# A change to a kernel

A Trainium2 kernel in raw Bass. Each change is traced through the code before it is run; then its result is given, and at the end why.

## The inputs

From the reference program:

~~~python
kernel_name = 'mk_perceiver_d1_seqx_r4_9ce5fa'
~~~

The reference program's inputs, by name, type and shape:

~~~text
x: float32 [2, 256, 256]
ctx_1024: float32 [2, 4096, 256]
L0_xattn_Wq: float32 [256, 1024]
L0_xattn_bq: float32 [1024]
L0_xattn_Wk: float32 [256, 1024]
L0_xattn_bk: float32 [1024]
L0_xattn_Wv: float32 [256, 1024]
L0_xattn_bv: float32 [1024]
L0_xattn_Wo: float32 [1024, 256]
L0_xattn_bo: float32 [256]
L0_attn_W_q: float32 [256, 256]
L0_attn_W_k: float32 [256, 256]
L0_attn_W_v: float32 [256, 256]
L0_attn_W_o: float32 [256, 256]
L0_attn_W_down_kv: float32 [256, 64]
L0_attn_W_up_k: float32 [64, 256]
L0_attn_W_up_v: float32 [64, 256]
L0_ffn_w_gate: float32 [704, 256]
L0_ffn_w_up: float32 [704, 256]
L0_ffn_w_down: float32 [256, 704]
~~~

## The kernel

This version passes the check below. Parts that the changes do not touch are left out, as marked.

~~~python
from contextlib import ExitStack
import concourse.bass as bass
from concourse import mybir
ALU = mybir.AluOpType
ACT = mybir.ActivationFunctionType
AX = mybir.AxisListType
F32 = mybir.dt.float32
F32R = mybir.dt.float32r
P = 128
class Tail:
    def __init__(self, st, nc, ctxT_hi, ctxT_lo, D, DL, F, S, B, H):
        KT, QT, FT = D // P, S // P, (F + P - 1) // P
        room = 2 * ctxT_hi.shape[1] * ctxT_hi.shape[2]
        def take(name, shape):
# ... lines 15 to 19 left out
            return st.enter_context(nc.sbuf_tensor(name, [P] + shape, F32))
# ... lines 21 to 23 left out
        self.win = take("ff_win", [2, FT, D])
# ... lines 25 to 30 left out
        self.kT, self.v, self.qT = take("sa_kT", [KT, B * S]), take("sa_v", [B * QT, D]), take("sa_qT", [KT, B * S])
# ... lines 32 to 36 left out
        sem = lambda name: st.enter_context(nc.semaphore(name))
# ... lines 38 to 40 left out
        self.decay_ok, self.kv_ok = sem("sa_decay_ok"), sem("sa_kv_ok")
        self.kvT_ps, self.kvT_ok, self.wc_ps, self.wc_ok = (sem(n) for n in ("sa_kvT_ps", "sa_kvT_ok", "sa_wc_ps",
                                                                              "sa_wc_ok"))
def perceiver_layer(nc, x, ctx, Wq, bq, Wk, bk, Wv, bv, Wo, bo, W_q, W_k, W_v, W_o, W_down_kv, W_up_k, W_up_v, w_gate,
                    w_up, w_down, out):
    B, S, D = x.shape
    DL, F = W_down_kv.shape[1], w_gate.shape[0]
    CTX = ctx.shape[1]
    KT = D // P
    HD = 64
    H = Wq.shape[1] // HD
    QT = S // P
    CH = 1024
    NCH = CTX // CH
    PIECE = 512
    NP = CTX // PIECE
    GH = 4
    GD = GH * HD
# ... lines 59 to 62 left out
    LEAD = 4
    KPP = PIECE // P
    TB = CH // (2 * P)
    KRING = 2
    VRING = 7
    ORING = 5
    PRING = 3
    SCALE = float(HD) ** -0.5
    EPS = 1e-5
    FIRST = 4
# ... lines 73 to 90 left out
    with ExitStack() as st:
        def sem(name):
            return st.enter_context(nc.semaphore(name))
        ident = st.enter_context(nc.sbuf_tensor("ident", [P, P], F32))
        y = st.enter_context(nc.sbuf_tensor("y", [P, R, D], F32))
        with nc.sbuf_tensor("ctxT_hi", [P, KT, CTX], F32R) as ctxT_hi, nc.sbuf_tensor("ctxT_lo", [P, KT, CTX], F32R) as ctxT_lo:
            pass
        tail = Tail(st, nc, ctxT_hi, ctxT_lo, D, DL, F, S, B, H)
        own = ExitStack()
        def ps(name, shape):
            return own.enter_context(nc.psum_tensor(name, shape, F32))
        def tile(name, shape, dt=F32):
            return own.enter_context(nc.sbuf_tensor(name, shape, dt))
        psS = ps("psS", [P, QT, CH])
        psT = ps("psT", [P, 2, 512])
        psO = ps("psO", [P, 512])
        psW = ps("psW", [P, 512])
        kT = tile("kT", [P, KRING, 2, 2, PIECE], F32R)
# ... lines 109 to 112 left out
        prob = tile("prob", [P, 3, CH])
        pT_hi = tile("pT_hi", [P, PRING, 512], F32R)
        pT_lo = tile("pT_lo", [P, PRING, 512], F32R)
        oT = tile("oT", [P, GH // 2, ORING, S])
        olow = tile("olow", [HD, S])
        wraw = tile("wraw", [P, 2, KT, GD])
        wo = tile("wo", [P, 2, D])
        wk_s = tile("wk_s", [P, 2, KT, GD], F32R)
        wv_s = tile("wv_s", [P, 2, KT, GD], F32R)
        wq_s = tile("wq_s", [P, 2, KT, GD], F32R)
        qraw = tile("qraw", [P, 2, S])
        q_hi = tile("q_hi", [P, 2, 2, S], F32R)
        q_lo = tile("q_lo", [P, 2, 2, S], F32R)
        xnT_hi = tile("xnT_hi", [P, KT, B * S], F32R)
        xnT_lo = tile("xnT_lo", [P, KT, B * S], F32R)
# ... lines 128 to 137 left out
        oweighed = tile("oweighed", [P, NCH, 2 * HD])
        on = tile("on", [P, QT, GD])
        o2T = oweighed[:, :, :].rearrange("p (t c) d -> p t (c d)", t=2)
        bkT = tile("bkT", [P, H // 2])
        bvT = tile("bvT", [P, H // 2])
        bqT = tile("bqT", [P, H // 2])
# ... lines 144 to 147 left out
        s_bn = tile("sa_bn", [P, 6])
        s_mv = tile("sa_mv", [P, R, 2])
        lv, lw, lt, lr = (tile(f"sa_l{i}", [P, R]) for i in range(4))
        s_eps = tile("sa_eps", [P, 1])
# ... lines 152 to 159 stand in the diff
                  oweighed[:, :, :].rearrange("p a d -> p (a d)")]
        s_x, s_bias = sem("s_x"), sem("s_bias")
        staged = [sem(f"staged{i}") for i in range(FIRST)]
        cst_in = sem("cst_in")
        raw_k, raw_v, raw_q, wo_in = sem("raw_k"), sem("raw_v"), sem("raw_q"), sem("wo_in")
        ident_ok, const_ok, bq8_ok = sem("ident_ok"), sem("const_ok"), sem("bq8_ok")
        ln_step, sd_ok, xn_ok, xnT_ps, xnT_h, xnT_l = (sem(f"ln{i}") for i in range(6))
        prep_ps, prep_h, prep_l = sem("prep_ps"), sem("prep_h"), sem("prep_l")
        k_ps, kraw_ok, khi_ok, k_split = sem("k_ps"), sem("kraw_ok"), sem("khi_ok"), sem("k_split")
# ... lines 169 to 174 stand in the diff
            sem(i) for i in ("negM_ok", "dif_ok", "edif_ok", "le_ok", "L_ok", "rL_ok", "wts_ok"))
        post_ps, comb = sem("post_ps"), sem("comb")
        o2_ps, o2_ok, y_ps, y_ok = sem("o2_ps"), sem("o2_ok"), sem("y_ps"), sem("y_ok")
        olow_ok = sem("olow_ok")
        bo_in, bo_ok, part = sem("bo_in"), sem("bo_ok"), sem("part")
        def wait(eng, s, val):
            if val > 0:
                eng.wait_ge(s, val)
# ... lines 183 to 190 left out
        def unit_at(u):
            piece = u // KT % NP
            return u % KT, slice(piece * PIECE, (piece + 1) * PIECE)
        def visit_first(n):
# ... lines 195 to 206 stand in the diff
        def late(name, shape):
            return st.enter_context(nc.sbuf_tensor(name, [P] + shape, F32))
        def kept(name, tiles, taken):
            size = 0
# ... lines 211 to 220 left out
        sw, wc, wu, hm, decay, win, wdn = tail.w, tail.wc, tail.wu[0:DL, :, :], tail.hm[:, :], tail.decay[:, :, :], tail.win, tail.wdn
        w_in, wg_in, wu_in, wd_in, masks = tail.w_in, tail.wg_in, tail.wu_in, tail.wd_in, tail.masks
        decay_ok, wc_ok = tail.decay_ok, tail.wc_ok
        s_xnT, latT, s_kT, s_v, s_qT, s_t = tail.xnT, tail.latT[0:DL, :], tail.kT, tail.v, tail.qT, tail.t
# ... lines 225 to 252 left out
        wq, wp, wt_ps, wt_ok = sem("ff_wq"), sem("ff_wp"), sem("ff_wt_ps"), sem("ff_wt_ok")
        fstat_ok, root, fxn_ok = sem("ff_stat"), sem("ff_root"), sem("ff_xnok")
        guess_ok = sem("ff_guess")
        first_v, first_p, chain, fsd_ok = (sem(n) for n in ("ff_first_v", "ff_first_p", "ff_chain", "ff_sdok"))
        xt_ps, xt_ok = sem("ff_xt_ps"), sem("ff_xt_ok")
        gate_ps, up_ps, eg_ok, gu_free = sem("ff_gate"), sem("ff_up"), sem("ff_eg"), sem("ff_gufree")
        hT_more = sem("ff_hTmore")
        hT_ps, hT_ok, d_ps, res_ok, stored = (sem(n) for n in ("ff_hTps", "ff_hTok", "ff_dps", "ff_res", "ff_out"))
        eps_ok = sem("sa_eps_ok")
        x1_ok, stat_ok, lguess, lroot, sxn_ok = (sem(f"sa_{i}") for i in ("x1", "stat", "lguess", "lroot", "xnok"))
        proj_ps, proj_ok = sem("sa_proj_ps"), sem("sa_proj_ok")
        qm_ok, qm_more, top_ok, ninth = sem("sa_qm_ok"), sem("sa_qm_more"), sem("sa_top_ok"), sem("ff_ninth")
        ss_ok, smax_ok, sexp_ok = sem("sa_s_ok"), sem("sa_max"), sem("sa_exp")
        st_ok, pT_ok, sav_ok = sem("sa_t"), sem("sa_pTok"), sem("sa_av")
        rl_ok, on_ok, turned, oT_ok, out_ps = (sem(n) for n in ("sa_rlok", "sa_on", "sa_turned", "sa_oTok", "sa_out_ps"))
# ... lines 268 to 305 left out
        @block.sync
        def _(sp):
            rows = lambda w, g: w.rearrange("(t p) n -> p t n", p=P)[:, :, cols(g)]
            def load_k(g):
# ... lines 310 to 324 stand in the diff
                if u > KT * FIRST:
                    wait(sp, prep_ps, u)
                if b == 1 and piece == 0:
# ... lines 328 to 343 stand in the diff
                    load_q(g + 1)
                    load_v(g + 1)
                if g == 0:
                    load_piece(0, 5)
                    load_piece(0, 6)
                    load_k(1)
                    load_piece(0, 7)
                    wait(sp, prep_ps, KT * NP)
                    sp.dma_start(cst[:, 0, :], bo.rearrange("(o n) -> o n", o=1).to_broadcast([P, D]))\
                        .then_inc(bo_in, 16)
                elif g == GP // 2 - 1:
                    for piece in range(3):
                        load_piece(1, piece)
                    load_k(g + 1)
                    for piece in range(3, 6):
                        load_piece(1, piece)
                elif g + 1 < GP:
                    load_k(g + 1)
# ... lines 362 to 365 left out
            wait(sp, k_ps, N)
            wait(sp, v_ps, N)
            for i, a in ((0, W_k), (1, W_v)):
                sp.dma_start(tail.w[:, i, :, :], a.rearrange("(t p) n -> p t n", p=P)).then_inc(tail.w_in[i], 16)
            sp.dma_start(tail.wd[:, :, :], W_down_kv.rearrange("(t p) n -> p t n", p=P)).then_inc(tail.w_in[4], 16)
            for i, a in ((2, W_q), (3, W_o)):
                sp.dma_start(tail.w[:, i, :, :], a.rearrange("(t p) n -> p t n", p=P)).then_inc(tail.w_in[i], 16)
            full = F // P * P
            sp.dma_start(tail.wu[0:DL, 0, :], W_up_k).then_inc(tail.w_in[5], 16)
            sp.dma_start(tail.wu[0:DL, 1, :], W_up_v).then_inc(tail.w_in[6], 16)
            wait(sp, tail.zero_ok, 1)
            for i, a, done in ((0, w_gate, tail.wg_in), (1, w_up, tail.wu_in)):
                sp.dma_start(tail.win[:, i, 0:F // P, :], a[0:full, :].rearrange("(j p) d -> p j d", p=P))\
                    .then_inc(done, 16)
                sp.dma_start(tail.win[0:F - full, i, F // P, :], a[full:F, :]).then_inc(done, 16)
            sp.dma_start(tail.wdn[:, :, :], w_down.rearrange("(t p) f -> p t f", p=P)).then_inc(tail.wd_in, 16)
            for r in range(R):
                sp.wait_ge(res_ok, r + 1)
                sp.dma_start(out.rearrange("b (t p) d -> p (b t) d", p=P)[:, r, :], res[:, r, :]).then_inc(stored, 16)
            sp.wait_ge(stored, 16 * R)
        @block.gpsimd
        def _(pool):
            pool.memset(ident[:, :], 0.0).then_inc(const_ok, 1)
            pool.memset(epst[:, :], EPS / SCALE ** 2).then_inc(const_ok, 1)
            pool.memset(s_eps[:, :], EPS).then_inc(eps_ok, 1)
            pool.wait_ge(const_ok, 2)
# ... lines 392 to 407 stand in the diff
                    wait(pool, q_ok, n + 1)
                    pool.tensor_copy(q_hi[other, 1, p, :], qraw[own, p, :]).then_inc(q_ok, 1)
                wait(pool, q_ok, n + 3)
                pool.tensor_tensor(q_lo[:, 0, p, :], qraw[:, p, :], q_hi[:, 0, p, :].bitcast(F32), ALU.subtract)\
                    .then_inc(q_ok, 1)
                for half in range(2):
                    own, other = slice(HD * half, HD * half + HD), slice(HD - HD * half, 2 * HD - HD * half)
                    wait(pool, q_ok, n + 4)
                    pool.tensor_tensor(q_lo[other, 1, p, :], qraw[own, p, :], q_hi[own, 0, p, :].bitcast(F32),
# ... lines 417 to 433 stand in the diff
                    old = m - VRING
                    wait(pool, av_ok, 4 * (old // GH * GH + GH - 1) + old % GH + 1)
                heads = vraw[:, :].rearrange("p (k h d) -> p k h d", k=2, h=GH)
                pool.tensor_copy(v[:, m % VRING, :, :, 0, :], heads).then_inc(v_hi, 1)
                wait(pool, v_hi, m + 1)
                pool.tensor_tensor(v[:, m % VRING, :, :, 1, :], heads, v[:, m % VRING, :, :, 0, :].bitcast(F32),
                                   ALU.subtract).then_inc(v_lo, 1)
                wait(pool, v_lo, m + 1)
            def newton(variance, minus_half, trial, inverse, done, base):
                pool.tensor_scalar(minus_half, variance, -0.5, None, ALU.mult).then_inc(done, 1)
                pool.tensor_scalar(inverse, inverse, GUESS, None, ALU.mult).then_inc(done, 1)
                for i in range(3):
# ... lines 446 to 450 left out
                    pool.tensor_scalar(trial, trial, 1.5, None, ALU.add).then_inc(done, 1)
                    pool.wait_ge(done, base + 5 + 4 * i)
                    pool.tensor_tensor(inverse, inverse, trial, ALU.mult).then_inc(done, 1)
            def input_norm(b):
                rows = slice(QT * b, QT * b + QT)
                pool.wait_ge(lguess, 2 * b + 2)
                newton(lv[:, rows], lw[:, rows], lt[:, rows], lr[:, rows], lroot, ROOT_OPS * b)
                pool.wait_ge(lroot, ROOT_OPS * (b + 1))
                for r in range(QT * b, QT * b + QT):
# ... lines 460 to 471 stand in the diff
                g, k = n // STEPS, n % STEPS
                if g + 1 < GP:
                    if k == 4:
                        wait(pool, q_ps, 2 * (g + 1))
                        split_w(g + 1, 1, wq_s, raw_q, wq_ok)
                    if k in (13, 15):
                        split_q(g + 1, (k - 13) // 2)
                    if k == STEPS - LEAD - 1:
                        wait(pool, k_ps, n + LEAD + 1)
                        split_w(g + 1, 1, wk_s, raw_k, wk_ok)
                        wait(pool, v_ps, n + LEAD + 1)
                        split_w(g + 1, 0, wv_s, raw_v, wv_ok)
                if n == FIRST + KT * FIRST:
                    wait(pool, bo_in, 16)
                    wait(pool, xn_ok, B * QT)
                    pool.tensor_tensor(y[:, :, :], y[:, :, :], cst[:, 0, :].unsqueeze(1).to_broadcast([P, B * QT, D]),
                                       ALU.add).then_inc(bo_ok, 1)
                if n == N - 7:
                    input_norm(0)
                split_piece(n + LEAD)
                split_v(n + LEAD)
# ... lines 493 to 502 left out
            wait(pool, k_ps, N)
            wait(pool, v_ps, N)
            pool.memset(tail.win[:, :, tail.win.shape[2] - 1, :], 0.0).then_inc(tail.zero_ok, 1)
# ... lines 506 to 516 left out
            pool.tensor_tensor(tail.w[:, 0, :, :], tail.w[:, 0, :, :], tail.w[:, 1, :, :], ALU.add).then_inc(tail.kv_ok, 1)
# ... lines 518 to 522 left out
            for c in range(CHUNKS):
# ... lines 524 to 533 left out
                pool.tensor_tensor(a, a, m, ALU.add).then_inc(wp, 1)
                pool.wait_ge(wp, 4 * c + 2)
                pool.tensor_tensor(a, a, m, ALU.subtract).then_inc(wp, 1)
# ... lines 537 to 548 left out
            pool.tensor_tensor(a, a, m, ALU.add).then_inc(first_p, 1)
            pool.wait_ge(first_p, 2)
            pool.tensor_tensor(a, a, m, ALU.subtract).then_inc(first_p, 1)
# ... lines 552 to 558 left out
                                   wamax[:, i, 0:nb].unsqueeze(2).to_broadcast([P, nb, BLOCK]), ALU.mult).then_inc(ninth, 1)
        @block.tensor
        def _(pe):
            mm = pe.matmul
# ... lines 563 to 571 stand in the diff
                        for half in range(2):
                            rows = slice(HD * half, HD * half + HD)
                            last = mm(psS[:, qt, half * PIECE:(half + 1) * PIECE], q[rows, (h + half) % 2, h // 2, qt * P:(qt + 1) * P],
                                      kT[rows, n // 2 % KRING, h % 2, part, :], start=(i == 0), stop=(i == 2))
                    last.then_inc(s_ok, 1)
            def turn(n, t):
# ... lines 578 to 580 left out
                for k in range(2):
                    for qt in range(QT):
                        last = pe.transpose(psT[:, t % 2, k * S + qt * P:k * S + qt * P + P],
                                            prob[:, prob_slot(n, qt), (2 * t + k) * P:(2 * t + k + 1) * P],
                                            ident[:, :])
                last.then_inc(t_ok, 1)
            def values(n, t):
# ... lines 588 to 592 left out
                if h == 0:
                    wait(pe, v_lo, unit + 1)
# ... lines 595 to 601 left out
            def project_k(m, dst):
                g, c, i = place(m)
                if m % STEPS == 0:
                    wait(pe, wk_ok, 2 * g + 2)
                piece = 2 * c + i % 2
                for j, (a, x_) in enumerate(((0, ctxT_hi), (1, ctxT_hi), (0, ctxT_lo))):
                    for kt in range(KT):
                        last = mm(dst, wk_s[:, a, kt, i // 2 * P:(i // 2 + 1) * P],
                                  x_[:, kt, piece * PIECE:(piece + 1) * PIECE],
                                  start=(j == 0 and kt == 0), stop=(j == 2 and kt == KT - 1))
                last.then_inc(k_ps, 1)
            def project_v(m, dst):
                g, c, i = place(m)
                if m % STEPS == 0:
                    wait(pe, wv_ok, 2 * g + 2)
                for k in range(2):
                    keys = slice((c * 8 + 2 * i + k) * P, (c * 8 + 2 * i + k + 1) * P)
                    for j, (a, x_) in enumerate(((0, ctxT_hi), (1, ctxT_hi), (0, ctxT_lo))):
                        for kt in range(KT):
                            last = mm(dst[:, k * GD:(k + 1) * GD], x_[:, kt, keys], wv_s[:, a, kt, :],
                                      start=(j == 0 and kt == 0), stop=(j == 2 and kt == KT - 1))
                last.then_inc(v_ps, 1)
            def project_q(g, p, dst):
                wait(pe, wq_ok, 2 * g + 2)
                b = g // QUADS
                for j, (a, x_) in enumerate(((0, xnT_hi), (1, xnT_hi), (0, xnT_lo))):
                    for kt in range(KT):
                        last = mm(dst, wq_s[:, a, kt, p * P:(p + 1) * P], x_[:, kt, b * S:(b + 1) * S],
                                  start=(j == 0 and kt == 0), stop=(j == 2 and kt == KT - 1))
                last.then_inc(q_ps, 1)
            def turn_ctx(u, src, dst):
                for k in range(KPP):
                    last = pe.transpose(dst[:, k * P:(k + 1) * P], src[:, k, u % KT * P:(u % KT + 1) * P], ident[:, :])
                last.then_inc(prep_ps, 1)
            def post(g, k, dst):
                p, qt = k // QT, k % QT
                wait(pe, oc_ok, STEPS * g + 12 + 2 * p + 2)
                for c in range(NCH):
                    last = pe.transpose(dst[:, c * P:(c + 1) * P], oT[:, p, out_slot(g, c), qt * P:(qt + 1) * P],
                                        ident[:, :])
                last.then_inc(post_ps, 1)
            def turn_o(g):
                wait(pe, comb, 8 * (g + 1))
                for half in range(2):
                    for qt in range(QT):
                        last = pe.transpose(psW[:, half * S + qt * P:half * S + (qt + 1) * P],
                                            on[:, qt, half * P:(half + 1) * P], ident[:, :])
                last.then_inc(o2_ps, 1)
            def project_o(g):
                wait(pe, wo_in, 16 * (g + 1))
                wait(pe, o2_ok, 2 * (g + 1))
                for qt in range(QT):
                    for half in range(2):
                        last = mm(psW[:, qt * D:(qt + 1) * D], o2T[:, half, qt * P:(qt + 1) * P], wo[:, half, :],
# ... lines 656 to 701 stand in the diff
                    wait(pe, vraw_ok, min(n + LEAD, N) - FIRST)
            dims = lambda d: slice(d * P, (d + 1) * P)
            rows_b = lambda b: slice(b * S, (b + 1) * S)
            def idle(dst, count):
                for _ in range(count):
                    mm(dst, ident[:, :], sw[:, 0, 0, :], start=True, stop=True)
            def turn_x(b, dst):
                pe.wait_ge(sxn_ok, QT * (b + 1))
                for kt in range(KT):
                    for j in range(QT):
                        last = pe.transpose(dst[:, kt * S + j * P:kt * S + (j + 1) * P],
                                            s_xn[:, QT * b + j, kt * P:(kt + 1) * P], ident[:, :])
# ... lines 714 to 900 left out
            for n in range(N):
# ... lines 902 to 911 left out
                elif k in (13, 15) and g + 1 < GP:
                    project_q(g + 1, (k - 13) // 2, psW[:, 0:S])
# ... lines 914 to 923 left out
                if n + 1 < N and visit_first(n):
                    scores(n + 1)
                turn(n, 0)
                turn(n, 1)
                if n + LEAD < N:
                    if 1 <= k < 5 and g >= 1:
                        wait(pe, comb, 8 * (g - 1) + 2 * (k - 1) + 1)
                    elif k == 5 and g >= 1:
                        wait(pe, o2_ok, 2 * g)
# ... lines 933 to 939 stand in the diff
                elif n == N - 2:
                    wait(pe, comb, 8 * g + 1)
                    post(g, 1, psW[:, :])
                elif n == N - 1:
                    unit_scores(0)
                turn(n, 2)
                turn(n, 3)
                early = prep_unit(n) is not None
                values(n, 0)
# ... lines 949 to 955 stand in the diff
                elif n == N - 3:
                    pe.wait_ge(proj_ok, projected(0, "lat"))
                    unit_q(0, psW[:, :])
# ... lines 959 to 968 left out
                if u is not None:
                    wait(pe, cst_in, 16 * (u // KT - FIRST + 1))
                    wait(pe, vraw_ok, n + LEAD + 1 - FIRST)
                    turn_ctx(u, cst, psW[:, :])
# ... lines 973 to 1033 left out
        def _(act):
            def exp(n, qt):
                g, c, h = place(n)
                wait(act, max_ok, 2 * n + qt + 1)
                wait(act, t_ok, 4 * n if qt else 4 * (n - 1))
                act.activation(prob[:, prob_slot(n, qt), :], psS[:, qt, :], ACT.Exp,
                               bias=negm[:, g % 2, h, qt, c:c + 1],
                               accum_out=lsum[:, g % 2, h, qt, c:c + 1]).then_inc(exp_ok, 1)
# ... lines 1042 to 1048 stand in the diff
            def v_high(m, src):
                wait(act, v_ps, m + 1)
                act.activation(v[:, m % VRING, :, :, 0, :], src.rearrange("p (k h d) -> p k h d", k=2, h=GH),
                               ACT.Copy).then_inc(v_hi, 1)
# ... lines 1053 to 1064 stand in the diff
                act.activation(ctxT_hi[:, half, keys], src, ACT.Copy).then_inc(prep_h, 1)
            def p_high(n, t):
                i = 4 * n + t
                wait(act, t_ok, i + 1)
                wait(act, av_ok, i - PRING + 1)
                act.activation(pT_hi[:, i % PRING, :], psT[:, t % 2, :], ACT.Copy).then_inc(ph_ok, 1)
            def o_out(g):
                wait(act, o2_ps, g + 1)
                for half in range(2):
                    pair = g % QUADS * 2 + half
                    act.activation(o2T[:, half, :], psW[:, half * S:(half + 1) * S], ACT.Identity,
                                   bias=bvT[:, pair:pair + 1]).then_inc(o2_ok, 1)
            def projected_out(b, kind, src):
                act.wait_ge(proj_ps, projected(b, kind))
                if kind == "lat":
                    act.activation(latT[:, b * S:(b + 1) * S], src[0:DL, 0:S], ACT.Copy).then_inc(proj_ok, 1)
                elif kind == "v":
                    act.activation(s_v[:, QT * b:QT * b + QT, :], src.rearrange("p (a d) -> p a d", a=QT), ACT.Copy)\
# ... lines 1083 to 1087 left out
            def weight_out(n):
# ... lines 1089 to 1096 left out
                elif n % 2 == 0:
                    act.activation(wdT[:, 0:FH, (c - 4) * P:(c - 3) * P],
                                   src[:, 0:FH * P].rearrange("p (j d) -> p j d", j=FH), ACT.Copy).then_inc(wt_ok, 1)
                else:
                    act.activation(wdT[:, FH:FT - 1, (c - 4) * P:(c - 3) * P],
                                   src[:, 0:(FH - 1) * P].rearrange("p (j d) -> p j d", j=FH - 1), ACT.Copy)
                    act.activation(wdT[0:LASTF, FT - 1, (c - 4) * P:(c - 3) * P],
                                   src[0:LASTF, (FH - 1) * P:FH * P], ACT.Copy).then_inc(wt_ok, 1)
            def unit_exp(u):
# ... lines 1106 to 1109 left out
                for qt in range(QT):
                    act.activation(s_p[:, u % 2, qt, :], s_t[:, u % 2, qt, :], ACT.Exp,
                                   bias=s_negm[:, u, qt:qt + 1], accum_out=s_lsum[:, b, qt, h:h + 1])\
                       .then_inc(sexp_ok, 1)
            def unit_turned_out(u):
# ... lines 1115 to 1117 left out
                act.activation(s_pT[:, u % 2, :, :], saT[:, u % 2, :, :], ACT.Copy).then_inc(pT_ok, 1)
# ... lines 1119 to 1123 left out
            def turned_out(b):
                act.wait_ge(turned, b + 1)
                act.activation(s_oT[:, :, b * S:(b + 1) * S], saO[:, b, :, :], ACT.Copy).then_inc(oT_ok, 1)
            def output_out(b):
                act.wait_ge(out_ps, b + 1)
                act.activation(y[:, QT * b:QT * b + QT, :], saO[:, b, :, :], ACT.Copy).then_inc(x1_ok, 1)
            def result_out(r):
                act.wait_ge(d_ps, r + 1)
                act.activation(res[:, r, :], psD[:, r % 2, 0, :], ACT.Copy).then_inc(res_ok, 1)
            def input_out(half):
                act.wait_ge(xt_ps, half + 1)
                act.activation(xqT[:, :, 2 * half * P:(2 * half + 2) * P], saO[:, half, :, :], ACT.Copy).then_inc(xt_ok, 1)
# ... lines 1136 to 1140 left out
            def hidden_out(n):
# ... lines 1142 to 1144 left out
                act.activation(hT[:, n % 2, 0:FH, :].rearrange("p a b -> p (a b)"), psX[:, 0, 0:FH * P],
                               ACT.Copy).then_inc(hT_ok, 1)
                if n < R - 1:
                    act.wait_ge(hT_ps, 2 * n + 2)
                    act.activation(hT[:, n % 2, FH:FT - 1, :].rearrange("p a b -> p (a b)"),
                                   psX[:, 1, 0:(FH - 1) * P], ACT.Copy)
                    act.activation(hT[0:LASTF, n % 2, FT - 1, :], psX[0:LASTF, 1, (FH - 1) * P:FH * P],
                                   ACT.Copy).then_inc(hT_ok, 1)
            def second_root():
                act.wait_ge(fstat_ok, 8)
                act.activation(s_sd[:, 2:4], s_mv[:, 2:4, 1], ACT.Sqrt, bias=s_eps[:, 0:1]).then_inc(fsd_ok, 1)
# ... lines 1156 to 1183 stand in the diff
                if k == 5 and g >= 1:
                    o_out(g - 1)
                elif k in (13, 15) and g + 1 < GP:
                    q_raw(g + 1, (k - 13) // 2, psW[:, 0:S])
                elif n == N - 4:
                    projected_out(0, "x", psW[:, :])
                elif n == N - 3:
                    wait(act, tail.wc_ps, 1)
                    act.activation(tail.wc[:, :, :].rearrange("p t n -> p (t n)"), psW[:, 0:KT * HD], ACT.Copy)\
# ... lines 1193 to 1227 left out
                act.activation(olow[:, :], psO[HD:2 * HD, 0:S], ACT.Copy).then_inc(olow_ok, 1)
# ... lines 1229 to 1280 left out
        def _(dve):
# ... lines 1282 to 1286 left out
            def p_low(n, t):
                i = 4 * n + t
                wait(dve, ph_ok, i + 1)
                dve.tensor_tensor(pT_lo[:, i % PRING, :], psT[:, t % 2, :], pT_hi[:, i % PRING, :].bitcast(F32),
                                  ALU.subtract).then_inc(pl_ok, 1)
            def v_low(m, src):
# ... lines 1293 to 1298 stand in the diff
                dve.tensor_tensor(ctxT_lo[:, half, keys], src, ctxT_hi[:, half, keys].bitcast(F32), ALU.subtract)\
                   .then_inc(prep_l, 1)
            wide = lambda a: a[:, :].unsqueeze(2).to_broadcast([P, GH * QT, NCH])
            def weigh_max(g):
                own = lambda a: flat4(a[:, g % 2, :, :, :])
                wait(dve, max_ok, 2 * STEPS * (g + 1))
                dve.tensor_reduce(negM[:, :], own(negm), AX.X, ALU.min).then_inc(negM_ok, 1)
                wait(dve, negM_ok, g + 1)
                dve.tensor_tensor(flat4(dif[:, :, :, :]), wide(negM), own(negm), ALU.subtract).then_inc(dif_ok, 1)
            def weigh_end(g):
                own = lambda a: flat4(a[:, g % 2, :, :, :])
                wait(dve, edif_ok, g + 1)
                wait(dve, exp_ok, 2 * STEPS * (g + 1))
                dve.tensor_tensor(flat4(le[:, :, :, :]), flat4(edif[:, :, :, :]), own(lsum), ALU.mult).then_inc(le_ok, 1)
                wait(dve, le_ok, g + 1)
                dve.tensor_reduce(L[:, :], flat4(le[:, :, :, :]), AX.X, ALU.add).then_inc(L_ok, 1)
# ... lines 1315 to 1320 left out
            def head_max(h):
                own = negm[:, last_group % 2, h, :, :]
                wait(dve, max_ok, 2 * (STEPS * last_group + 12 + h) + 2)
                dve.tensor_reduce(negM[:, QT * h:QT * h + QT], own, AX.X, ALU.min).then_inc(negM_ok, 1)
                wait(dve, negM_ok, GP + h)
                dve.tensor_tensor(dif[:, h, :, :], negM[:, QT * h:QT * h + QT].unsqueeze(2).to_broadcast([P, QT, NCH]),
                                  own, ALU.subtract).then_inc(dif_ok, 1)
            def head_end(h):
# ... lines 1329 to 1334 left out
                dve.tensor_reduce(L[:, pair], le[:, h, :, :], AX.X, ALU.add).then_inc(L_ok, 1)
# ... lines 1336 to 1348 left out
            def weigh_out(g, k, src):
# ... lines 1350 to 1356 left out
                for a in range(2):
                    own = slice(HD * a, HD * a + HD)
# ... lines 1359 to 1361 left out
            def add_out(g, k):
# ... lines 1363 to 1366 left out
                dve.tensor_reduce(on[:, qt, p * P:(p + 1) * P], oweighed[:, :, :].rearrange("p c d -> p d c"), AX.X,
                                  ALU.add).then_inc(comb, 1)
            def add_y(g):
# ... lines 1370 to 1373 left out
                rows = y[:, b * QT:(b + 1) * QT, :].rearrange("p q d -> p (q d)")
                dve.tensor_tensor(rows, psW[:, :], rows, ALU.add).then_inc(y_ok, 1)
            I32 = mybir.dt.int32
            def quantize(op, src, a, m, amax, rs, done):
# ... lines 1378 to 1397 left out
                elif op == 7:
                    dve.tensor_tensor(a, a, m, ALU.add).then_inc(done, 1)
                elif op == 8:
                    dve.tensor_tensor(a, a, m, ALU.subtract).then_inc(done, 1)
# ... lines 1402 to 1485 left out
            def guess(variance, shifted, inverse, done, base):
                dve.tensor_scalar(shifted, variance, EPS, None, ALU.add).then_inc(done, 1)
# ... lines 1488 to 1490 left out
            def input_guess(b):
                rows = slice(QT * b, QT * b + QT)
                wait(dve, stat_ok, 2 * QT * (b + 1))
                guess(s_mv[:, rows, 1], lv[:, rows], lr[:, rows], lguess, 2 * b)
# ... lines 1495 to 1500 left out
            dve.wait_ge(sd_ok, 1)
            dve.reciprocal(sd[:, :], sd[:, :]).then_inc(sd_ok, 1)
            dve.wait_ge(sd_ok, 2)
# ... lines 1504 to 1527 stand in the diff
                    maximum(n + 1, 0)
                if 1 <= k < 5 and g >= 1:
                    weigh_out(g - 1, k - 1, psW[:, :])
# ... lines 1531 to 1636 left out
~~~

## The check

Each version is built for the chip and then run in the instruction-level simulator with its race detector on. The run must end, and the outputs must be finite and agree with the reference within bounds. A version can fail by a data race, a semaphore race, a deadlock, NaN or inf, wrong values, a read of memory that it has not written, or a refusal by the build. The simulator fills memory that was never written with NaN and refuses most reads of bytes that still belong to an earlier tile.

## Change 1, to the kernel above

~~~diff
--- before.py
+++ after.py
@@ -152,8 +152,8 @@
         s_xn = cst
         own.close()
         xn = prob[:, 0, :].rearrange("p (b d) -> p b d", d=D)[:, 0:B * QT, :]
-        staging = [oT[:, i, 0:KPP, :] if i < 2 else prob[:, i - 1, :].rearrange("p (k d) -> p k d", k=KPP)
-                   for i in range(FIRST)]
+        staging = [oT[:, i, 0:KPP, :] for i in range(2)] + [
+            tail.win[:, 0, 0:KPP, :], prob[:, 2, :].rearrange("p (k d) -> p k d", k=KPP)]
         bank_S = [psS[:, a, i:i + 512] for a in range(QT) for i in (0, 512)]
         bank_T = [psT[:, i, :] for i in range(2)]
         raw_of = [kraw[:, 0, :], kraw[:, 1, :], on[:, :, :].rearrange("p a d -> p (a d)"),
@@ -169,6 +169,8 @@
         v_ps, v_hi, v_lo, vraw_ok = sem("v_ps"), sem("v_hi"), sem("v_lo"), sem("vraw_ok")
         wk_ok, wv_ok, wq_ok = sem("wk_ok"), sem("wv_ok"), sem("wq_ok")
         q_ps, qraw_ok, q_ok = sem("q_ps"), sem("qraw_ok"), sem("q_ok")
+        second_h, second_l, pair0_h, pair0_l = (sem(i) for i in ("second_h", "second_l", "pair0_h", "pair0_l"))
+        wq_first_in = sem("wq_first_in")
         s_ok, max_ok, exp_ok = sem("s_ok"), sem("max_ok"), sem("exp_ok")
         t_ok, ph_ok, pl_ok, av_ok, oc_ok = (sem(i) for i in ("t_ok", "ph_ok", "pl_ok", "av_ok", "oc_ok"))
         negM_ok, dif_ok, edif_ok, le_ok, L_ok, rL_ok, wts_ok = (
@@ -195,12 +197,18 @@
             g, k = n // STEPS, n % STEPS
             visit = (g >= 1 and 1 <= k <= 6) or (g + 1 < GP and k in (13, 15))
             return visit and prep_unit(n - 1) is None
+        def pieces_split(m):
+            return 4 * (m if m >= 1 else m + 1)
+        def pairs_split(g, p):
+            return 6 * (2 * g + p)
         def prob_slot(n, qt):
             return (2 * n + qt) % 3
         def out_slot(g, c):
             return (NCH * g + c) % ORING
         ctx_t = ctx.rearrange("b (n t p) d -> b n p t d", t=KPP, p=P)
         cols = lambda g: slice(g % QUADS * GD, (g % QUADS + 1) * GD)
+        khi_second = pT_hi[:, 0, :]
+        wq_first = wo[:, :, :]
         flat4 = lambda a: a.rearrange("p h q c -> p (h q) c")
         def ps_late(name, shape):
             return st.enter_context(nc.psum_tensor(name, shape, F32))
@@ -310,15 +318,15 @@
                 wait(sp, wq_ok, 2 * (g + 1) if g else 0)
                 sp.dma_start(wraw[:, 1, :, :], rows(Wk, g)).then_inc(raw_k, 16)
             def load_q(g):
-                wait(sp, wk_ok, 2 * max(g, 1))
-                if g == 1:
-                    wait(sp, wq_ok, 2)
+                wait(sp, wk_ok, 2 * g)
                 sp.dma_start(wraw[:, 1, :, :], rows(Wq, g)).then_inc(raw_q, 16)
             def load_v(g):
                 wait(sp, wv_ok, 2 * g)
                 sp.dma_start(wraw[:, 0, :, :], rows(Wv, g)).then_inc(raw_v, 16)
             def load_wo(g):
                 wait(sp, y_ps, g)
+                if g == 0:
+                    wait(sp, wq_ok, 2)
                 sp.dma_start(wo[:, :, :], Wo.rearrange("(g t p) n -> g p t n", t=2, p=P)[g % QUADS]).then_inc(wo_in, 16)
             def load_piece(b, piece):
                 u = KT * (b * NP + piece)
@@ -328,16 +336,16 @@
                     wait(sp, bo_ok, 1)
                 sp.dma_start(cst[:, :, :], ctx_t[b, piece]).then_inc(cst_in, 16)
             sp.dma_start(y[:, :, :], x.rearrange("b (t p) d -> p (b t) d", p=P)).then_inc(s_x, 16)
+            load_k(0)
             for i in range(2):
                 sp.dma_start(staging[i], ctx_t[0, i]).then_inc(staged[i], 16)
-            load_k(0)
+            sp.dma_start(wq_first, rows(Wq, 0)).then_inc(wq_first_in, 16)
             load_v(0)
             for dst, src in ((bkT, bk), (bvT, bv), (bqT, bq)):
                 sp.dma_start(dst[:, :], src.rearrange("(a p) -> p a", p=P), allow_slow_non_contiguous=True)\
                     .then_inc(s_bias, 16)
             for i in range(2, FIRST):
                 sp.dma_start(staging[i], ctx_t[0, i]).then_inc(staged[i], 16)
-            load_q(0)
             load_piece(0, 4)
             for g in range(GP):
                 if g + 1 < GP:
@@ -392,16 +400,21 @@
             pool.affine_select(out=ident[:, :], in_=ident[:, :], compare_op=ALU.not_equal, fill=1.0, base=0,
                                pattern=[[-1, P]], channel_multiplier=1).then_inc(ident_ok, 1)
             def split_w(g, slot, w_s, raw, done):
-                wait(pool, raw, 16 * (g + 1))
-                src = wraw[:, slot, :, :]
+                if raw is not raw_q:
+                    wait(pool, raw, 16 * (g + 1))
+                elif g:
+                    wait(pool, raw_q, 16 * g)
+                else:
+                    wait(pool, wq_first_in, 16)
+                src = wraw[:, slot, :, :] if g or w_s is not wq_s else wq_first
                 pool.tensor_copy(w_s[:, 0, :, :], src).then_inc(done, 1)
                 wait(pool, done, 2 * g + 1)
                 pool.tensor_tensor(w_s[:, 1, :, :], src, w_s[:, 0, :, :].bitcast(F32), ALU.subtract)\
                     .then_inc(done, 1)
                 wait(pool, done, 2 * g + 2)
             def split_q(g, p):
-                n = 6 * (2 * g + p)
-                wait(pool, qraw_ok, 2 * g + p + 1)
+                n = pairs_split(g, p) - 6
+                wait(pool, qraw_ok, 2 * g + p)
                 pool.tensor_copy(q_hi[:, 0, p, :], qraw[:, p, :]).then_inc(q_ok, 1)
                 for half in range(2):
                     own, other = slice(HD * half, HD * half + HD), slice(HD - HD * half, 2 * HD - HD * half)
@@ -417,17 +430,17 @@
                                        ALU.subtract).then_inc(q_ok, 1)
                 wait(pool, q_ok, n + 6)
             def split_piece(m):
-                wait(pool, kraw_ok, m + 1)
+                wait(pool, kraw_ok, m if m else 1)
                 raw = raw_of[m] if m < FIRST else kraw[:, m % 2, :]
                 pool.tensor_copy(khi[:, :], raw).then_inc(khi_ok, 1)
-                wait(pool, khi_ok, m + 1)
+                wait(pool, khi_ok, m if m else 1)
                 half = slice(HD * (m % 2), HD * (m % 2) + HD)
                 for h in range(2):
                     own = slice(HD * h, HD * h + HD)
                     pool.tensor_copy(kT[half, m // 2 % KRING, h, 0, :], raw[own, :]).then_inc(k_split, 1)
                     pool.tensor_tensor(kT[half, m // 2 % KRING, h, 1, :], raw[own, :], khi[own, :].bitcast(F32),
                                        ALU.subtract).then_inc(k_split, 1)
-                wait(pool, k_split, 4 * m + 4)
+                wait(pool, k_split, pieces_split(m))
             def split_v(m):
                 wait(pool, vraw_ok, m + 1 - FIRST)
                 if m >= VRING:
@@ -460,12 +473,10 @@
                     pool.tensor_scalar(s_xn[:, r, :], y[:, r, :], s_mv[:, r, 0:1], lr[:, r:r + 1], ALU.subtract, ALU.mult)\
                         .then_inc(sxn_ok, 1)
             split_w(0, 1, wk_s, raw_k, wk_ok)
+            split_w(0, 1, wq_s, raw_q, wq_ok)
             split_w(0, 0, wv_s, raw_v, wv_ok)
             split_piece(0)
-            split_piece(1)
-            split_w(0, 1, wq_s, raw_q, wq_ok)
-            for p in range(2):
-                split_q(0, p)
+            split_q(0, 1)
             split_piece(2)
             split_piece(3)
             for n in range(N - LEAD):
@@ -563,9 +574,14 @@
             def scores(n):
                 g, c, h = place(n)
                 if n % 2 == 0:
-                    wait(pe, k_split, 4 * (n + 2))
+                    wait(pe, k_split, pieces_split(n + 1))
+                if n == 0:
+                    wait(pe, second_h, 3)
+                    wait(pe, second_l, 2)
+                    wait(pe, pair0_h, 3)
+                    wait(pe, pair0_l, 3)
                 if c == 0:
-                    wait(pe, q_ok, 6 * (2 * g + h // 2 + 1))
+                    wait(pe, q_ok, pairs_split(g, h // 2))
                 for qt in range(QT):
                     wait(pe, exp_ok, 2 * (n - 1) + qt + 1)
                     for i, (q, part) in enumerate(((q_hi, 0), (q_lo, 0), (q_hi, 1))):
@@ -656,46 +672,43 @@
                                   start=(half == 0), stop=(half == 1))
                 last.then_inc(y_ps, 1)
             pe.wait_ge(ident_ok, 1)
+            for u in range(4):
+                if u % KT == 0:
+                    pe.wait_ge(staged[u // KT], 16)
+                turn_ctx(u, staging[u // KT], bank_S[u])
             pe.wait_ge(xn_ok, B * QT)
             for kt in range(KT):
                 for r in range(B * QT):
-                    last = pe.transpose(bank_S[kt][:, r * P:(r + 1) * P], xn[:, r, kt * P:(kt + 1) * P], ident[:, :])
+                    last = pe.transpose(bank_T[kt][:, r * P:(r + 1) * P], xn[:, r, kt * P:(kt + 1) * P], ident[:, :])
                 last.then_inc(xnT_ps, 1)
-            for u in range(4):
+            pe.wait_ge(prep_l, 2)
+            project_k(0, psO[:, :])
+            pe.wait_ge(prep_l, 4)
+            project_k(1, psW[:, :])
+            pe.wait_ge(xnT_l, KT)
+            project_q(0, 0, bank_S[0][:, 0:S])
+            project_v(0, bank_S[2])
+            project_q(0, 1, bank_S[1][:, 0:S])
+            project_v(1, bank_S[3])
+            pe.wait_ge(kraw_ok, 1)
+            project_k(2, psO[:, :])
+            pe.wait_ge(qraw_ok, 1)
+            pe.wait_ge(v_lo, 2)
+            scores(0)
+            project_v(2, bank_T[0])
+            project_k(3, psW[:, :])
+            project_v(3, bank_T[1])
+            for u in range(4, 8):
                 if u % KT == 0:
                     pe.wait_ge(staged[u // KT], 16)
-                turn_ctx(u, staging[u // KT], (bank_S[2], bank_S[3], bank_T[0], bank_T[1])[u])
-            pe.wait_ge(prep_l, 2)
-            project_k(0, psO[:, :])
-            project_v(0, psW[:, :])
-            pe.wait_ge(prep_l, 4)
-            pe.wait_ge(xnT_l, KT)
-            project_k(1, bank_S[0])
-            project_v(1, bank_S[1])
-            pe.wait_ge(staged[2], 16)
-            for u in range(4, 6):
-                turn_ctx(u, staging[2], bank_T[u % 2])
-            project_k(2, bank_S[2])
-            project_v(2, bank_S[3])
-            pe.wait_ge(kraw_ok, 1)
-            project_q(0, 0, psO[:, 0:S])
-            pe.wait_ge(v_lo, 1)
-            project_q(0, 1, psW[:, 0:S])
-            pe.wait_ge(kraw_ok, 2)
-            project_k(3, bank_S[0])
-            pe.wait_ge(v_lo, 2)
-            project_v(3, bank_S[1])
-            pe.wait_ge(staged[3], 16)
-            for u in range(6, 8):
-                pe.wait_ge(prep_l, u - 1)
-                turn_ctx(u, staging[3], bank_T[u % 2])
-            pe.wait_ge(kraw_ok, 4)
-            pe.wait_ge(v_lo, 4)
-            scores(0)
-            pe.wait_ge(prep_l, 8)
+                if u < 6:
+                    pe.wait_ge(v_lo, u - 1)
+                else:
+                    pe.wait_ge(kraw_ok, u - 4)
+                turn_ctx(u, staging[u // KT], (bank_T[0], bank_T[1], psO[:, :], psW[:, :])[u - 4])
             def bank_free(n):
                 if n == 0:
-                    pe.wait_ge(qraw_ok, 2)
+                    pe.wait_ge(prep_l, 8)
                 elif prep_unit(n - 1) is not None:
                     wait(pe, prep_l, prep_unit(n - 1) + 1)
                 else:
@@ -933,7 +946,7 @@
                     elif k == 6 and g >= 1:
                         wait(pe, y_ok, g)
                     elif k in (13, 15) and g + 1 < GP:
-                        wait(pe, qraw_ok, 2 * (g + 1) + (k - 13) // 2 + 1)
+                        wait(pe, qraw_ok, 2 * (g + 1) + (k - 13) // 2)
                     project_k(n + LEAD, psW[:, :])
                 elif n == N - 3:
                     project_lat(0, psW[:, :])
@@ -949,7 +962,7 @@
                 if not early:
                     values(n, 1)
                 if n + LEAD < N:
-                    wait(pe, kraw_ok, n + LEAD + 1)
+                    wait(pe, kraw_ok, n + LEAD)
                     project_v(n + LEAD, psW[:, :])
                 elif n == N - 4:
                     turn_kv()
@@ -1042,7 +1055,7 @@
             def k_raw(m, src):
                 wait(act, k_ps, m + 1)
                 if m >= FIRST:
-                    wait(act, k_split, 4 * (m - 1))
+                    wait(act, k_split, pieces_split(m - 2))
                 dst = raw_of[m] if m < FIRST else kraw[:, m % 2, :]
                 pair = m // STEPS % QUADS * 2 + m % GH // 2
                 act.activation(dst, src, ACT.Identity, bias=bkT[:, pair:pair + 1]).then_inc(kraw_ok, 1)
@@ -1053,12 +1066,26 @@
             def q_raw(g, p, src):
                 pair = g % QUADS * 2 + p
                 wait(act, q_ps, 2 * g + p + 1)
-                wait(act, q_ok, 6 * (2 * (g - 1) + p + 1))
+                wait(act, q_ok, pairs_split(g - 1, p))
                 act.activation(qraw[:, p, :], src, ACT.Identity, bias=bqT[:, pair:pair + 1]).then_inc(qraw_ok, 1)
             def v_copy(m, src):
                 wait(act, v_ps, m + 1)
                 wait(act, v_lo, m)
                 act.activation(vraw[:, :], src, ACT.Copy).then_inc(vraw_ok, 1)
+            def second_piece_high():
+                wait(act, k_ps, 2)
+                act.activation(khi_second, psW[:, :], ACT.Identity, bias=bkT[:, 0:1]).then_inc(second_h, 1)
+                for h in range(2):
+                    own = slice(HD * h, HD * h + HD)
+                    act.activation(kT[HD:2 * HD, 0, h, 0, :], psW[own, :], ACT.Identity, bias=bkT[own, 0:1])\
+                        .then_inc(second_h, 1)
+            def first_pair_high():
+                wait(act, q_ps, 1)
+                act.activation(q_hi[:, 0, 0, :], bank_S[0][:, 0:S], ACT.Identity, bias=bqT[:, 0:1]).then_inc(pair0_h, 1)
+                for half in range(2):
+                    own, other = slice(HD * half, HD * half + HD), slice(HD - HD * half, 2 * HD - HD * half)
+                    act.activation(q_hi[other, 1, 0, :], bank_S[0][own, 0:S], ACT.Identity, bias=bqT[own, 0:1])\
+                        .then_inc(pair0_h, 1)
             def prep_high(u, src):
                 half, keys = unit_at(u)
                 wait(act, prep_ps, u + 1)
@@ -1156,28 +1183,26 @@
             act.wait_ge(ln_step, 2 * B * QT)
             act.wait_ge(const_ok, 2)
             act.activation(sd[:, :], mv[:, :, 1], ACT.Sqrt, scale=SCALE ** -2, bias=epst[:, 0:1]).then_inc(sd_ok, 1)
+            for u in range(4):
+                prep_high(u, bank_S[u])
             for kt in range(KT):
                 act.wait_ge(xnT_ps, kt + 1)
-                act.activation(xnT_hi[:, kt, :], bank_S[kt], ACT.Copy).then_inc(xnT_h, 1)
-            for u in range(4):
-                prep_high(u, (bank_S[2], bank_S[3], bank_T[0], bank_T[1])[u])
+                act.activation(xnT_hi[:, kt, :], bank_T[kt], ACT.Copy).then_inc(xnT_h, 1)
             act.wait_ge(bq8_ok, 1)
             k_raw(0, psO[:, :])
-            v_high(0, psW[:, :])
-            k_raw(1, bank_S[0])
-            v_high(1, bank_S[1])
-            for u in range(4, 6):
-                prep_high(u, bank_T[u % 2])
-            k_raw(2, bank_S[2])
-            v_high(2, bank_S[3])
-            for p in range(2):
-                q_raw(0, p, (psO, psW)[p][:, 0:S])
-            v_high(3, bank_S[1])
-            for u in range(6, 8):
-                prep_high(u, bank_T[u % 2])
-            k_raw(3, bank_S[0])
+            second_piece_high()
+            first_pair_high()
+            v_high(0, bank_S[2])
+            q_raw(0, 1, bank_S[1][:, 0:S])
+            v_high(1, bank_S[3])
+            k_raw(2, psO[:, :])
             for qt in range(QT):
                 exp(0, qt)
+            v_high(2, bank_T[0])
+            k_raw(3, psW[:, :])
+            v_high(3, bank_T[1])
+            for u in range(4, 8):
+                prep_high(u, (bank_T[0], bank_T[1], psO[:, :], psW[:, :])[u - 4])
             for n in range(N):
                 g, k = n // STEPS, n % STEPS
                 c, h = k // GH, k % GH
@@ -1293,6 +1318,20 @@
                 wait(dve, v_hi, m + 1)
                 dve.tensor_tensor(v[:, m % VRING, :, :, 1, :], src.rearrange("p (k h d) -> p k h d", k=2, h=GH),
                                   v[:, m % VRING, :, :, 0, :].bitcast(F32), ALU.subtract).then_inc(v_lo, 1)
+            def second_piece_low():
+                for h in range(2):
+                    own = slice(HD * h, HD * h + HD)
+                    wait(dve, second_h, 3)
+                    dve.scalar_tensor_tensor(kT[HD:2 * HD, 0, h, 1, :], psW[own, :], bkT[own, 0:1],
+                                             khi_second[own, :].bitcast(F32), ALU.add, ALU.subtract).then_inc(second_l, 1)
+            def first_pair_low():
+                wait(dve, pair0_h, 3)
+                dve.scalar_tensor_tensor(q_lo[:, 0, 0, :], bank_S[0][:, 0:S], bqT[:, 0:1], q_hi[:, 0, 0, :].bitcast(F32),
+                                         ALU.add, ALU.subtract).then_inc(pair0_l, 1)
+                for half in range(2):
+                    own, other = slice(HD * half, HD * half + HD), slice(HD - HD * half, 2 * HD - HD * half)
+                    dve.scalar_tensor_tensor(q_lo[other, 1, 0, :], bank_S[0][own, 0:S], bqT[own, 0:1],
+                                             q_hi[own, 0, 0, :].bitcast(F32), ALU.add, ALU.subtract).then_inc(pair0_l, 1)
             def prep_low(u, src):
                 half, keys = unit_at(u)
                 wait(dve, prep_h, u + 1)
@@ -1504,24 +1543,25 @@
             for r in range(B * QT):
                 dve.tensor_scalar(xn[:, r, :], y[:, r, :], mv[:, r, 0:1], sd[:, r:r + 1], ALU.subtract, ALU.mult)\
                    .then_inc(xn_ok, 1)
+            for u in range(4):
+                prep_low(u, bank_S[u])
             for kt in range(KT):
                 dve.wait_ge(xnT_h, kt + 1)
-                dve.tensor_tensor(xnT_lo[:, kt, :], bank_S[kt], xnT_hi[:, kt, :].bitcast(F32), ALU.subtract)\
+                dve.tensor_tensor(xnT_lo[:, kt, :], bank_T[kt], xnT_hi[:, kt, :].bitcast(F32), ALU.subtract)\
                    .then_inc(xnT_l, 1)
-            for u in range(4):
-                prep_low(u, (bank_S[2], bank_S[3], bank_T[0], bank_T[1])[u])
             dve.wait_ge(s_bias, 16 * 3)
             dve.tensor_scalar(bqT[:, :], bqT[:, :], SCALE, None, ALU.mult).then_inc(bq8_ok, 1)
-            v_low(0, psW[:, :])
-            v_low(1, bank_S[1])
-            for u in range(4, 6):
-                prep_low(u, bank_T[u % 2])
-            v_low(2, bank_S[3])
-            v_low(3, bank_S[1])
-            for u in range(6, 8):
-                prep_low(u, bank_T[u % 2])
+            dve.wait_ge(bq8_ok, 1)
+            second_piece_low()
+            first_pair_low()
+            v_low(0, bank_S[2])
+            v_low(1, bank_S[3])
             for qt in range(QT):
                 maximum(0, qt)
+            v_low(2, bank_T[0])
+            v_low(3, bank_T[1])
+            for u in range(4, 8):
+                prep_low(u, (bank_T[0], bank_T[1], psO[:, :], psW[:, :])[u - 4])
             for n in range(N):
                 g, k = n // STEPS, n % STEPS
                 if n + 1 < N and not visit_first(n):
~~~

### Trace

1. Hunks in order.
 - staging[2] moves from prob[:,1] to tail.win[:,0,0:4,:]. staging[3] stays in prob[:,2].
 - Six semaphores are added: second_h, second_l, pair0_h, pair0_l, wq_first_in, plus the helpers pieces_split and pairs_split. khi_second aliases pT_hi slot 0 and wq_first aliases wo.
 - SP: load_q(0) is replaced by a DMA into wq_first; the waits of load_q and load_wo change; load_k(0) moves earlier.
 - Pool: split_w, split_q and split_piece counts change; split_piece(1) and split_q(0,0) are dropped.
 - PE: scores waits, preamble bank plan, bank_free(0), qraw_ok and kraw_ok thresholds change.
 - ACT and DVE: direct splits of piece 1 and pair 0 from PSUM; new preamble orders.

 Correction to the second line: five semaphores are named there, so five are added.

2. k counts. kraw_ok now rises by k_raw(0), k_raw(2), k_raw(3), k_raw(4): 1, 2, 3, 4. `wait(pool, kraw_ok, m if m else 1)` gives 1, 2, 3, 4 for m = 0, 2, 3, 4. khi_ok runs the same way. k_split reaches 4, 8, 12, 16 after m = 0, 2, 3, 4; pieces_split gives 4, 8, 12, 16, and 4 for m = 1. scores(2) waits for pieces_split(3) = 12. k_raw(4) overwrites kraw[0] after k_split 8, past split_piece(0). The last trip m = N-1 waits for 4(N-1), the exact total. PE's `wait(pe, kraw_ok, n + LEAD)` at n = 0 is 4, which is k_raw(4). These close.

3. q counts. qraw_ok: q_raw(0,1) is 1, (1,0) is 2, (1,1) is 3. split_q waits for 2g+p: 1, 2, 3. q_ok base is pairs_split-6: 0 for (0,1), 6 for (1,0). scores at c = 0 of group 0 waits for 0 (h = 0) and 6 (h = 2). q_raw(1,0) waits for 0: is qraw[:,0] still being read? No earlier instruction writes or reads it, since pair 0 goes straight from bank_S[0]. q_raw(1,1) waits for 6, the end of split_q(0,1). PE at g = 0, k = 13 waits for 2. Closed.

4. Wq. `sp.dma_start(wq_first, rows(Wq, 0))` puts [128,2,256] into wo [128,2,D]; KT = 2 and D = 256 follow from the shape of x. For g = 1, raw_q has had one DMA and the wait is 16. load_q(1) overwrites wraw[:,1] after wk_ok 2, both reads of Wk0. load_k(1) waits for wq_ok 4, after the second Wq split. load_wo(0) waits for wq_ok 2, both reads of wo. Pool reaches that split after wk only, needing DMAs issued earlier, so SP cannot block itself there.

5. PE preamble banks. Units 0..3 go to bank_S[0..3]; xn goes to bank_T[0], bank_T[1].
 - project_k(0) to psO after prep_l 2; project_k(1) to psW after prep_l 4.
 - project_q(0,0) into bank_S[0]: the prior readers finished by prep_l 4, and prep_low(u) itself waits for prep_h u+1. The same covers project_v(0) in bank_S[2], project_q(0,1) in bank_S[1] and project_v(1) in bank_S[3].
 - project_k(2) to psO after kraw_ok 1, the sole reader.
 - scores(0) writes all four S banks. Bank 0 is freed by pair0_h 3 and pair0_l 3, bank 1 by qraw_ok 1, banks 2 and 3 by v_lo 2.
 - project_v(2) and (3) to bank_T after xnT_l 2; project_k(3) to psW after second_h 3 and second_l 2.
 - Unit 4 waits for v_lo 3, unit 5 for v_lo 4, unit 6 for kraw_ok 2 (psO), unit 7 for kraw_ok 3 (psW). All match their last readers.
 ACT and DVE never read one bank together: each low waits for its highs, as the Trainium skill's PSUM page requires by bank and quadrant.

6. The removed `pe.wait_ge(prep_l, 8)`. Does turn(0,0) write psT[0] while prep_low(4) reads it? exp_ok does not cover that, since exp(0) precedes prep_high(4) on ACT. The wait now sits in bank_free(0). Its call is left out. project_q at k = 13 writes psW ahead of turn(n,0), so a psW guard belongs before the turns in that part; the printed order supports a call before the turns but does not show it. With it, psT, psO and psW are all free.

7. Deadlock walk. PE units 0..3 need only ident_ok and staging; DVE runs its norm, then prep_low. ACT: Sqrt, prep_high 0..3, xnT_hi, k_raw(0), second_piece_high (k_ps 2), first_pair_high (q_ps 1), v_high(0), q_raw(0,1), v_high(1), k_raw(2). PE gives k_ps 3 after kraw_ok 1 only. scores(0) needs k_split 4 from Pool: wk, wq, wv, piece 0, none of which needs scores. exp(0) needs max_ok, and DVE reaches maximum(0) after v_low(1). Then v_low(2), v_low(3) feed units 4 and 5; k_raw(3) precedes prep_high(4). No cycle.

8. Direct splits. Piece 1 has m%2 = 1, so the old path filled kT[64:128, 0, h, part]; the new lines do likewise from psW[own]. k_ps 2 is project_k(1). The DVE op takes psW (one PSUM tensor), a pointer scalar bkT[own] and khi_second[own]; its inputs start at one partition. The legality of the 0-to-64 output offset matches the engines' per-operand start addressing, and the kept `olow` copy also crosses 64 partitions from PSUM. The pair 0 lines reproduce q_hi[other,1], q_lo[:,0], q_lo[other,1]. Values: Identity adds the bias in fp32, and ADD then SUBTRACT yields the same residue. bkT and bqT are loaded, and bqT scaled, before use: ACT waits for bq8_ok, and DVE has s_bias 48 and its own bq8_ok wait, which a same-engine pointer scalar needs.

9. khi_second is pT_hi[:,0]. p_high(0,0) overwrites it after t_ok 1, after PE's second_l 2, so both low reads are done. Later Pool writes to q_lo or kT[64:128] follow PE's waits on pair0_l and second_l through q_ps/k_ps and the raw copies.

10. Staging. exp(0,1) writes prob[:,1], formerly staging[2]; that is why it moved. staging[3] in prob[:,2] is first overwritten by exp(1,0), prob_slot 2, after prep_high(7) on ACT, which needed prep_ps 8. tail.win shares the ctxT space: could ctxT writes for units 0..5 hit it before turns 4 and 5? The take order at lines 21 to 23 is left out. If w (2048 floats) precedes win, win starts at or past column 2048 of ctxT_hi half 0, piece 4 or later, written from unit 8, after turns 4 and 5. The late loads and the memset into win wait for k_ps N.

11. Weighing. Every printed count, bank handover and operand closes. The riskiest access is turn(0,0) into psT against prep_low(4), closed by `pe.wait_ge(prep_l, 8)` in bank_free(0) provided the call precedes the turns. Next is staging[2] in tail.win, dependent on the layout. Both point to a pass, with a race as the alternative.

Verdict before the run: it passes the check (chance of passing: 81 in 100).

### Result

The version passed the check. It also gave the right result on a Trainium2 chip.

## Why change 1 passed

A near version failed with a data race:

~~~text
PsumBankConflict: PSUM bank conflict (core 0): DVE READ(psW) and the earlier Activation READ(psW) both use PSUM bank 7, partitions 0-31, and nothing orders them: the earlier instruction is Activation instruction #10 and engine DVE is only synchronized with Activation instructions through #9.
Prior Instruction I-13857 : ACT Activation out=[dt.float32r@kT_set+262144:[[4096, 64], [1, 512]]] in=[dt.float32@psW_set:[[512, 64], [1, 512]], dt.float32@bkT_set:[[8, 64], [1, 1]], 1, 0] func=ActivationFunctionType.Identity  update:S[second_h]++1
[cut]
~~~

From that version to this one:

~~~diff
--- before.py
+++ after.py
@@ -1322,5 +1322,5 @@
                 for h in range(2):
                     own = slice(HD * h, HD * h + HD)
-                    wait(dve, second_h, 1)
+                    wait(dve, second_h, 3)
                     dve.scalar_tensor_tensor(kT[HD:2 * HD, 0, h, 1, :], psW[own, :], bkT[own, 0:1],
                                              khi_second[own, :].bitcast(F32), ALU.add, ALU.subtract).then_inc(second_l, 1)
~~~

The tightest place is the direct split of K piece 1. `second_piece_high()` issues three ScalarE reads of `psW`: one into `khi_second`, then one of each 64-partition half of `psW` into the `h` = 0 and `h` = 1 slots of `kT[HD:2 * HD]`. Each adds 1 to `second_h`. `second_piece_low()` then has VectorE read the same `psW`.

Its data needs only `khi_second`, so a count of 1 looks sufficient. The near version waited for 1 and failed. The message names a VectorE read and Activation #10, an Identity from `psW_set` into `kT_set` that updates `second_h`, with VectorE synchronized only through #9. #9 is likely the `khi_second` read and #10 the h = 0 copy.

Both are reads, yet they share bank 7, partitions 0-31. `wait(dve, second_h, 3)` puts all three ScalarE reads first, and the count can reach 3 only by those three increments.

The deciding rule is that two engines may not access one PSUM bank and quadrant unordered, read against read included. The message enforces it. The Trainium skill's PSUM page states it too and measured `PSUM_COLLISION` and mostly wrong data for ScalarE-read with VectorE-read. The near version on a chip is not run. `first_pair_low()` follows the same pattern with `wait(dve, pair0_h, 3)`.

The trace in hindsight. The forecast was right. Step 5 decided it: "each low waits for its highs", by bank and quadrant, is exactly what the near version broke. The trace did not say that `khi_second` alone needs only a count of 1, and step 11 ranked `turn(0,0)` against `prep_low(4)` as riskier. Step 1's "Six semaphores" was corrected there to five. 

Two steps leaned on left-out lines: step 6 on where `bank_free` is called, and step 10 on the order of the `take` calls that places `tail.win` (its column 2048 was a guess). The simulator pass settles that neither breaks the check, though not the exact layout. The partition-crossing writes in step 8 were accepted by the build, and the chip run gave the right result with them.

To carry over. When a change makes ScalarE and VectorE split one PSUM result directly, check that the second engine waits for the first engine's last read of that bank, not merely for the increment that delivers the operand it needs.
